# A change to a kernel

A Trainium2 kernel in raw Bass. Each change is traced through the code before it is run; then its result is given, and at the end why.

## The inputs

From the reference program:

~~~python
kernel_name = 'mk_conv_seq_d2_conv_nhwc768_r4_d220d0'
~~~

The reference program's inputs, by name, type and shape:

~~~text
x: float32 [4, 16, 16, 192]
L0_conv_ln1_g: float32 [192]
L0_conv_ln1_b: float32 [192]
L0_conv_qkv_w: float32 [192, 576]
L0_conv_qkv_b: float32 [576]
L0_conv_proj_w: float32 [192, 192]
L0_conv_proj_b: float32 [192]
L0_conv_rel_pos_h: float32 [27, 16]
L0_conv_rel_pos_w: float32 [27, 16]
L0_conv_ln2_g: float32 [192]
L0_conv_ln2_b: float32 [192]
L0_conv_fc1_w: float32 [192, 768]
L0_conv_fc1_b: float32 [768]
L0_conv_fc2_w: float32 [768, 192]
L0_conv_fc2_b: float32 [192]
L1_conv_w1: float32 [2, 8, 24, 24]
L1_conv_b1: float32 [2, 8, 24]
L1_conv_w2: float32 [2, 8, 24, 24]
L1_conv_b2: float32 [2, 8, 24]
~~~

## The kernel

This version passes the check below. Parts that the changes do not touch are left out, as marked.

~~~python
from contextlib import ExitStack
import concourse.bass as bass
from concourse import mybir
import numpy as np
F32 = mybir.dt.float32
F32R = mybir.dt.float32r
ALU = mybir.AluOpType
ACT = mybir.ActivationFunctionType
AX = mybir.AxisListType
B, H, W, C = 4, 16, 16, 192
NH, HD, WS = 12, 16, 14
MLP = 768
EPS = 1e-6
CF = C // 2
NT = B * H * W // 128
HH = NH // 2
WIN = WS * WS
HWIN = WIN // 2
GC = B * WIN
QB, QR, QN = GC, GC + 128, GC + 256
PADB = (WS - 2) * WS
PADR = WS * (WS - 2) + (WS - 2) * 2
KB, KPB = GC, GC + 112
KR = KPB + PADB
KPR = KR + 128
KN = KPR + PADR
BIG = 1e30
NB = 8
BS = C // NB
SHRINK = 0.01
NW = 9
CAS = C + 2
# ... lines 33 to 39 left out
    def key(col, kh, kw):
        for part in range(2):
            k[64 + 2 * kh + part, col] = 1
            k[96 + 2 * kw + part, col] = 1
# ... lines 44 to 67 left out
            n += 1
    n = KPR
    for kh in range(WS):
        for kw in range(2, WS):
            key(n, kh, kw)
            n += 1
    for kh in range(2, WS):
        for kw in range(2):
            key(n, kh, kw)
            k[124, n] = -BIG
            n += 1
    t["qrows"], t["krows"] = q, k
    w = np.arange(W)
    tw = np.zeros((W, 8, 2))
    tw[:, 0, 0] = 1
    tw[:, 0, 1] = np.cos(np.pi * w)
    for j in range(1, 8):
        tw[:, j, 0] = np.cos(2 * np.pi * j * w / W)
        tw[:, j, 1] = np.sin(2 * np.pi * j * w / W)
    fw = np.zeros((8, W, 8, 2, 8))
    for h in range(8):
        fw[h, :, :, :, h] = tw
    kept = [0, 8] + list(range(1, 8))
    flip = np.zeros((8, W, NW, 8))
    for h in range(8):
        for v, f in enumerate(kept):
            flip[h, (-f) % W, v, 7 - h] = 1
    t["fw"] = np.concatenate([fw.reshape(128, 128), flip.reshape(128, NW * 8)], 1)
    c, f = np.meshgrid(np.arange(C), np.arange(CAS) % C, indexing="ij")
    a = 2 * np.pi * ((c * f) % C) / C
    t["cas"] = (np.cos(a) - np.sin(a)).reshape(2, CF, CAS).transpose(1, 0, 2)
    b, h = np.meshgrid(np.arange(B), np.arange(H), indexing="ij")
    b, h = b.ravel(), h.ravel()
    u = (h + 9) % H
    g = 2 * np.pi * ((b[:, None] * b[None] * 4 + h[:, None] * u[None]) % 16) / 16
    cg, sg = np.cos(g), np.sin(g)
    z = np.zeros((64, 64))
    t["fg"] = np.concatenate([np.block([[cg, z], [z, cg]]), np.block([[-sg, z], [z, -sg]]),
                              np.concatenate([cg, -sg]), np.concatenate([-sg, -cg])], 1)
    cg, sg = cg.T, sg.T
    t["ig"] = np.concatenate([np.block([[cg, z], [z, cg]]), np.block([[-sg, z], [z, -sg]]),
                              np.block([[cg, cg], [-sg, sg]]), np.block([[-sg, -sg], [-cg, cg]])], 1)
    for name, m in (("iw14", 14), ("iw8", 8)):
        iw = np.zeros((NW, m, 8, 2, m))
        for v, f in enumerate(kept):
            for x in range(m):
                iw[v, x, :, :, x] = tw[f]
        t[name] = iw.reshape(NW * m, 16 * m)
    return {n: np.ascontiguousarray(v, np.float32) for n, v in t.items()}
def bank_order():
    count, place = [0] * 8, {}
    def add(key, bank):
        place[key] = (bank, count[bank])
        count[bank] += 1
    turn = [0]
    def rotate(keys):
        for key in keys:
            add(key, turn[0] % 8)
            turn[0] += 1
    rotate([("hT", bp, f) for bp in range(2) for f in range(2)])
    rotate([("relp", a) for a in range(2)])
    rotate([("q", 0, g) for g in range(3)])
    rotate([("k", 0, g) for g in range(3)])
    rotate([("rel", 0, a, p) for a in range(2) for p in range(2)])
    rotate([("v", n) for n in range(6)])
    beside = [("q", 1, g) for g in range(3)] + [("k", 1, g) for g in range(3)]
    beside += [("rel", 1, a, p) for a in range(2) for p in range(2)]
    for i, key in enumerate(beside):
        add(key, 2 + i % 4)
    for h in range(NH):
        for u in range(6):
            add(("S", h, u), (0, 1, 7)[(6 * h + u) % 3])
            add(("E", h, u), (2, 3, 5)[(6 * h + u) % 3])
        add(("pvg", h), 4)
    for n in range(1, NH + 3):
        if n <= NH:
            add(("mx", n - 1), 6)
        if n >= 4 and n % 2 == 0:
            add(("pvw", n // 2 - 2), 6)
        if n == NH + 1:
            add("f1c", 6)
    for n in range(2):
        for u in range(2):
            add(("eT", u, n), u)
    add(("wT", 0), 0)
    turn[0] = 1
    rotate([("wT", 1), ("eT", 0, 2), ("eT", 1, 2)])
    rotate([("oT", f, bp) for bp in (2, 0, 1) for f in range(2)])
    rotate([("pr", n) for n in range(4)])
    rotate(["w2T", "b2w", "w2p"])
    rotate([("mT", 0, f) for f in range(2)])
    rotate([("f1", 0, m) for m in range(5)])
    rotate([("mT", 1, f) for f in range(2)])
    rotate([("f1", 0, 5)] + [("f1", 1, m) for m in range(6)])
    rotate([("f2", n) for n in range(4)])
    rotate([("fa", n, f) for n in range(4) for f in range(2)])
    rotate([("fb", n) for n in range(4)])
    rotate([("fc", f, p) for f in range(2) for p in range(2)])
    rotate([("m1", f, x, p) for p in range(2) for f in range(2) for x in range(2)])
    rotate([("m2", n) for n in range(3)])
    rotate([("ia", f, n) for n in range(3) for f in range(2)])
    rotate([("ib", n) for n in range(4)])
    rotate([("ic", n) for n in range(4)])
    return place
def build(nc, a):
    place = bank_order()
    ctx = ExitStack()
    with ctx:
        def sb(name, shape, dt=F32):
            return ctx.enter_context(nc.sbuf_tensor(name, shape, dt))
        def sem(name):
            return ctx.enter_context(nc.semaphore(name))
        bank = [ctx.enter_context(nc.psum_tensor(f"bank{i}", [128, 512], F32)) for i in range(8)]
        bank_full = [sem(f"bank_full{i}") for i in range(8)]
        bank_free = [sem(f"bank_free{i}") for i in range(8)]
        def ps(key):
            return bank[place[key][0]]
        def filled(key):
            return bank_full[place[key][0]]
        def emptied(key):
            return bank_free[place[key][0]]
        def is_full(key):
            return bank_full[place[key][0]], place[key][1] + 1
        def is_read(key):
            return bank_free[place[key][0]], place[key][1] + 1
        def is_free(key):
            return bank_free[place[key][0]], place[key][1]
        ident = sb("ident", [128, 128])
        mask6 = sb("mask6", [CF, HH])
        xt = sb("xt", [128, NT, C])
        ln1 = sb("ln1", [CF, 2, 2])
        ln2 = sb("ln2", [CF, 2, 2])
        bqkv = sb("bqkv", [CF, 6])
        bk4 = sb("bk4", [CF, 2])
        bv = sb("bv", [128, C])
        pb = sb("pb", [128, C])
        f2b = sb("f2b", [128, C])
        f1b = sb("f1b", [128, 6])
        gelu_warm = sb("gelu_warm", [128, 1])
        f1s = sb("f1s", [128, 6])
        stats = sb("stats", [128, 2, NT, 6])
        mv = sb("mv", [128, 2, NT, 2])
        veps = sb("veps", [128, 2, NT])
        mhalf = sb("mhalf", [128, NT])
        rstd = sb("rstd", [128, 2, NT])
        wproj = sb("wproj", [CF, 2, C])
        with ExitStack() as early:
            wqkv = early.enter_context(nc.sbuf_tensor("wqkv", [CF, 2, 3 * C], F32))
            relpos = early.enter_context(nc.sbuf_tensor("relpos", [2 * WS - 1, 2, HH, HD], F32))
        wf1 = sb("wf1", [CF, 2, 2, MLP], F32R)
        wf2 = sb("wf2", [128, 6, C])
        half4 = sb("half4", [CF, NB // 2])
        w12 = sb("w12", [CF, 2, 2, 2, BS])
        b1c = sb("b1c", [CF, 2, 2])
        b20c = sb("b20c", [CF, 2])
        b2r = sb("b2r", [128, 2, C])
        NOP, NOK = 4, 5
        Q_STEPS = [(0, 0), (0, 1), (0, 2)]
        K_STEPS = [(0, 3), (0, 4), (0, 5)]
        R_STEPS = [(1, 0), (1, 1), (1, 2), (1, 3)]
        W_STEPS = [(8, 3), (9, 3), (10, 3), (11, 3)]
        B_STEPS = [(NH + 1, u) for u in range(6)]
        AHEAD = 2
        negmax = sb("negmax", [128, 2, 10])
        negmax2 = sb("negmax2", [128, 2, 20])
        maxg = sb("maxg", [16, 2, HWIN], F32R)
        maxw = sb("maxw", [4, 2, 128], F32R)
        def raw(t):
            return t.bitcast(F32)
        ARENA = 33440
        arena = sb("arena", [128, ARENA])
        with ExitStack() as scores:
            qop = scores.enter_context(nc.sbuf_tensor("qop", [128, NOP, QN], F32R))
            kop = scores.enter_context(nc.sbuf_tensor("kop", [128, NOK, KN], F32R))
        with ExitStack() as mlp:
            h2t = mlp.enter_context(nc.sbuf_tensor("h2t", [CF, 2, 2, 1024], F32R))
        later = sb("later", [128, NOP * QN + NOK * KN])
        def layout(*items, at=0):
            views = []
            for rows, dims, dt in items:
                n = int(np.prod(dims))
                v = arena[0:rows, at:at + n]
                if dt is not F32:
                    v = v.bitcast(dt)
                names = "abcdefg"[:len(dims)]
                if len(dims) > 1:
                    v = v.rearrange(f"p ({' '.join(names)}) -> p {' '.join(names)}",
                                    **{names[i]: dims[i] for i in range(len(dims))})
                views.append(v)
                at += n
            assert at <= ARENA, at
            return views
        (relc, q2, k2, relw, qf, h1t, vaug, ev, evw) = layout(
            (84, (2, 2, 2, QN), F32R),
            (CF, (2, 2, QN), F32R),
            (CF, (2, 2, KN), F32R),
            (CF, (2, WS, 84), F32),
            (CF, (2, 1024), F32),
            (CF, (2, QN), F32),
            (128, (11, NH, 32), F32),
            (128, (NH, WIN), F32),
            (128, (NH // 2, 128), F32))
        relw_at = 2 * 2 * 2 * QN + 2 * 2 * QN + 2 * 2 * KN
        vaug_at = relw_at + 2 * WS * 84 + 2 * 1024 + 2 * QN
        ev_end = vaug_at + 11 * NH * 32 + NH * WIN + NH // 2 * 128
        pg, = layout((HWIN, (B, 2 * WIN), F32), at=ev_end)
        pwb, pwr = layout(
            (112, (2, 3 * 128), F32),
            (128, (2, 3 * 128), F32), at=vaug_at - 2 * QN)
        xn_at = vaug_at + 11 * NH * 32
        wf1_raw, = layout((CF, (2, MLP), F32))
        xn = arena[:, xn_at:xn_at + NT * C].rearrange("p (t c) -> p t c", t=NT)
        rows_at = xn_at + NT * C
        rows_k = arena[64:128, rows_at:rows_at + KN]
        rows_q = arena[64:128, rows_at + KN:rows_at + KN + QN]
        x1_at = 2 * MLP + 2 * 1024
        gl_at = x1_at + 3 * NT * C
        on, onw, rden, rdenw = layout(
            (HWIN, (2, B, C), F32),
            (128, (2, C), F32),
            (HWIN, (2, NH, B), F32),
            (128, (NH, 2), F32), at=gl_at + 6 * 1024)
        ot, x1, x1b, x1n, gl = layout(
            (CF, (2, 1024), F32),
            (128, (NT, C), F32),
            (128, (NT, C), F32),
            (128, (NT, C), F32),
            (128, (6, 1024), F32), at=2 * MLP)
        fw, cas, fg, ig, iw14, iw8 = layout(
            (128, (200,), F32), (CF, (2, CAS), F32), (128, (384,), F32), (128, (512,), F32),
            (NW * 14, (224,), F32), (NW * 8, (128,), F32), at=relw_at)
        wsum, wbd, w2t, wps, wab, bsum, bs = layout(
            (CF, (2, 2, 2, BS), F32),
            (CF, (2, 2, 2, CF), F32),
            (CF, (2, 2, CF), F32),
            (CF, (2, CF), F32),
            (CF, (2, 2, CF), F32),
            (128, (C,), F32),
            (128, (C,), F32), at=relw_at + 200 + 2 * CAS + 384 + 512 + 224 + 128)
        def over(at, rows, a, b):
            return later[0:rows, at:at + a * b].rearrange("p (a b) -> p a b", a=a)
# ... lines 309 to 377 left out
        GROUPS = [(0, 2 * WIN), (2 * WIN, 4 * WIN), (GC, QN)]
        def win(t, piece, b0, nb):
            if piece == "G":
                return t[:, b0 * WIN:(b0 + nb) * WIN].rearrange("p (b h w) -> p b h w", b=nb, h=WS)
            if piece == "B":
                return t[:, QB + b0 * 28:QB + (b0 + nb) * 28].rearrange("p (b h w) -> p b h w", b=nb, h=2)
            return t[:, QR + b0 * 32:QR + (b0 + nb) * 32].rearrange("p (b h w) -> p b h w", b=nb, h=H)
        def nat(t, piece, nb):
            v = t.rearrange("p (b h w) -> p b h w", b=nb, h=H)
            return {"G": v[:, :, 0:WS, 0:WS], "B": v[:, :, WS:H, 0:WS], "R": v[:, :, :, WS:W]}[piece]
# ... lines 388 to 419 left out
            def second_product_over(h):
                sp.wait_ge(*is_full(("E", h, 4)))
                sp.wait_ge(*is_full(("E", h, 5)))
            def load_q(h):
                f, j = h // HH, h % HH
                if h >= NOP:
                    second_product_over(h - NOP)
                for g in range(3):
                    sp.wait_ge(*is_read(("q", f, g)))
                for part in range(2):
                    src = q2[HD * j:HD * (j + 1), f, part, None, :].to_broadcast([HD, 2, QN])
                    sp.dma_start(raw(qop[32 * part:32 * part + 32, h % NOP]), raw(src)).then_inc(q_loaded[h % NOP], 16)
            def load_k(h):
                f, j = h // HH, h % HH
                if h >= NOK:
                    second_product_over(h - NOK)
                for g in range(3):
                    sp.wait_ge(*is_read(("k", f, g)))
                sp.wait_ge(k_padded, 2 * (f + 1))
                for copy in range(2):
                    sp.dma_start(raw(kop[32 * copy:32 * copy + 32, h % NOK]),
                                 raw(k2[HD * j:HD * (j + 1), f])).then_inc(k_loaded[h % NOK], 16)
            def load_maxima(h):
                sp.wait_ge(*is_read(("mx", h)))
                sp.dma_start(raw(qop[126:128, h % NOP, 0:GC]), raw(maxg[:, h % 2])).then_inc(maxg_loaded[h % 2], 16)
                sp.dma_start(raw(qop[126:128, h % NOP, QB:QN]), raw(maxw[:, h % 2])).then_inc(maxw_loaded[h % 2], 16)
# ... lines 446 to 481 left out
        def _(pool):
# ... lines 483 to 494 left out
            def halves(row):
                return row.rearrange("n o -> (n o)").rearrange("(f p) -> p f", p=CF)
            later_inputs = (
                    (pb[:], a["proj_b"].partition_broadcast(128)),
                    (f2b[:], a["fc2_b"].partition_broadcast(128)),
                    (f1b[:], a["fc1_b"].rearrange("(m p) -> p m", p=128)),
                    (ln2[:, :, 0], a["ln2_g"].rearrange("(f p) -> p f", p=CF)),
                    (ln2[:, :, 1], a["ln2_b"].rearrange("(f p) -> p f", p=CF)),
# ... lines 503 to 514 left out
            def pad_k(f):
                pool.wait_ge(*is_read(("k", f, 2)))
                for at, n in ((KPB + 16, PADB - 16), (KPR, PADR)):
                    nc.gpsimd.tensor_copy(k2[:, f, :, at:at + n],
                                          k2[:, f, :, KPB:KPB + 1].to_broadcast([CF, 2, n])).then_inc(k_padded, 1)
# ... lines 520 to 544 left out
            for t in range(NT):
                nc.gpsimd.tensor_tensor(xt[:, t], xt[:, t], pb[:], ALU.add).then_inc(xpb_done, 1)
            for i in range(2):
                nc.gpsimd.tensor_tensor(wsum[:, i, 0], w12[:, i, 0], w12[:, i, 1], ALU.add).then_inc(wsum_done, 1)
                nc.gpsimd.tensor_tensor(wsum[:, i, 1], w12[:, i, 0], w12[:, i, 1], ALU.subtract).then_inc(wsum_done, 1)
            pool.wait_ge(wsum_done, 4)
# ... lines 551 to 556 left out
            pool.wait_ge(wbd_done, 4)
            nc.gpsimd.tensor_tensor(wps[:], wbd[:, 1, 0], wbd[:, 1, 1], ALU.add).then_inc(wps_done, 1)
            nc.gpsimd.tensor_tensor(bsum, b2r[:, 0], b2r[:, 1], ALU.add).then_inc(bsum_done, 1)
            for i in range(2):
                pool.wait_ge(veps_done, 3 + i)
                nc.gpsimd.tensor_tensor(rstd[:, 1, 4 * i:4 * i + 4], veps[:, 1, 4 * i:4 * i + 4],
                                        mhalf[:, 0:4], ALU.pow).then_inc(rstd_done, 1)
            for n in range(4):
                pool.wait_ge(*is_read(("pr", n)))
                for t in (2 * n, 2 * n + 1):
                    nc.gpsimd.tensor_tensor(x1b[:, t], x1[:, t], f2b[:], ALU.add).then_inc(x1b_done, 1)
        def normalised(eng, key, f, bp, into):
            eng.wait_ge(*is_full(key))
            for piece in "GBR":
                ins = into(win(h1t[:, f], piece, 2 * bp, 2), nat(ps(key)[0:CF, :], piece, 2))
            ins.then_inc(emptied(key), 1)
        def outputs_read(eng, copy, f, bp):
            key = ("oT", f, bp)
            eng.wait_ge(*is_full(key))
            if bp < 2:
                ins = copy(nat(ot[:, f, 512 * bp:512 * bp + 512], "G", 2),
                           ps(key)[0:CF, 0:2 * WIN].rearrange("p (b h w) -> p b h w", b=2, h=WS))
            else:
                copy(nat(ot[:, f], "B", B), ps(key)[0:CF, 0:112].rearrange("p (b h w) -> p b h w", b=B, h=2))
                ins = copy(nat(ot[:, f], "R", B),
                           ps(key)[0:CF, 128:256].rearrange("p (b h w) -> p b h w", b=B, h=H))
            ins.then_inc(emptied(key), 1)
        def fa_read(eng, copy, n, f):
            key = ("fa", n, f)
            eng.wait_ge(*is_full(key))
            src = ps(key)[0:CF, 0:400].rearrange("p (t m) -> p t m", t=2)
            dst = ya[:, f].rearrange("p (m g) -> p m g", m=16)[:, :, 16 * n:16 * n + 16]
            copy(dst.rearrange("p m (t h) -> p t m h", t=2),
                 src[:, :, 0:128].rearrange("p t (m h) -> p t m h", m=16))
            dst = an[:, f].rearrange("p (v g) -> p v g", v=NW)[:, :, 16 * n:16 * n + 16]
            copy(dst.rearrange("p v (t h) -> p t v h", t=2),
                 src[:, :, 128:200].rearrange("p t (v h) -> p t v h", v=NW)).then_inc(emptied(key), 1)
        def ia_read(eng, copy, n, f):
            key = ("ia", f, n)
            eng.wait_ge(*is_full(key))
            dst = iv[:, f].rearrange("p (m g) -> p m g", m=16)
            if n < 2:
                copy(dst[:, :, 28 * n:28 * n + 28].rearrange("p m (t g) -> p t m g", t=2),
                     ps(key)[0:CF, 0:448].rearrange("p (t m g) -> p t m g", t=2, m=16)).then_inc(emptied(key), 1)
            else:
                copy(dst[:, :, 56:64],
                     ps(key)[0:CF, 0:128].rearrange("p (m g) -> p m g", m=16)).then_inc(emptied(key), 1)
        def pair(key):
            return ps(key)[:, 0:2 * CAS].rearrange("p (j c) -> p j c", j=2)
        def k_places(key, f, g, part):
            c0, c1 = GROUPS[g]
            src = ps(key)[0:CF, 0:c1 - c0]
            if g < 2:
                return k2[:, f, part, c0:c1], src
            dst = k2[:, f, part, KB:KB + 2 * (KR - KB)].rearrange("p (g c) -> p g c", g=2)[:, :, 0:128]
            return dst, src.rearrange("p (g c) -> p g c", g=2)
        @block.scalar
        def _(act):
# ... lines 615 to 630 left out
            def rel_high(f, axis, p):
                key = ("rel", f, axis, p)
                act.wait_ge(*is_full(key))
                for src, dst in rel_pieces(axis, ps(key)[0:84, :], p, relc[:, f, axis, 0]):
                    ins = nc.scalar.copy(dst, src)
                ins.then_inc(r_high, 1)
# ... lines 637 to 651 left out
            def k_high_part(f, g):
                key = ("k", f, g)
                act.wait_ge(*is_full(key))
                dst, src = k_places(key, f, g, 0)
                nc.scalar.activation(dst, src, ACT.Identity, bias=bk4[:, f:f + 1]).then_inc(k_high, 1)
# ... lines 657 to 662 left out
            for n in range(NH + 3):
                m = n - 2
                for u in range(6):
                    if (n, u) in Q_STEPS:
                        q_high_part(1, Q_STEPS.index((n, u)))
                    if (n, u) in K_STEPS:
                        k_high_part(1, K_STEPS.index((n, u)))
                    if (n, u) in R_STEPS:
                        rel_high(1, *divmod(R_STEPS.index((n, u)), 2))
                    if (n, u) in W_STEPS:
                        c, x = divmod(W_STEPS.index((n, u)), 2)
                        act.wait_ge(wf1_in, 16 * (2 * c + x + 1))
                        act.wait_ge(late_in, 15 * 16)
# ... lines 676 to 712 left out
            def h2_high_part(bp):
                for f in range(2):
                    key = ("mT", bp, f)
                    act.wait_ge(*is_full(key))
                    nc.scalar.copy(h2t[:, 0, f, 512 * bp:512 * bp + 512], ps(key)[0:CF, :]).then_inc(h2_high, 1)
            h2_high_part(0)
            act.wait_ge(*is_read("f1c"))
            for n in range(2):
                for m in range(6):
# ... lines 722 to 725 left out
                    nc.scalar.activation(gl[:, m, 512 * n:512 * n + 512], ps(key)[:, :], ACT.Gelu,
                                         bias=f1s[:, m:m + 1]).then_inc(emptied(key), 1)
            for n in range(4):
                fa_read(act, nc.scalar.copy, n, 0)
# ... lines 730 to 748 left out
        def _(dve):
            def pair_stats(ln, i, src):
                for t in (2 * i, 2 * i + 1):
                    ins = nc.vector.bn_stats(stats[:, ln, t], src[:, t])
                ins.then_inc(stats_done, 1)
            def mean_and_variance(ln, i):
                dve.wait_ge(stats_done, 4 * ln + 2 * i + 2)
                for t in range(4 * i, 4 * i + 4):
                    ins = nc.vector.bn_aggr(mv[:, ln, t], stats[:, ln, t])
                ins.then_inc(mean_done, 1)
                dve.wait_ge(mean_done, 2 * ln + i + 1)
                nc.vector.tensor_scalar(veps[:, ln, 4 * i:4 * i + 4], mv[:, ln, 4 * i:4 * i + 4, 1], EPS, None,
                                        ALU.add).then_inc(veps_done, 1)
            nc.vector.memset(vaug[:, :, :, HD:2 * HD], 1.0).then_inc(ones_set, 1)
            for i in range(4):
# ... lines 764 to 780 left out
            for bp in range(2):
                normalised(dve, ("hT", bp, 1), 1, bp, lambda dst, src: nc.vector.tensor_scalar(
                    dst, src, ln1[:, 1, 0:1], ln1[:, 1, 1:2], ALU.mult, ALU.add))
            dve.wait_ge(rel_in, 48)
            for ax in range(2):
# ... lines 786 to 794 left out
            def rel_low(f, axis, p):
                key = ("rel", f, axis, p)
                dve.wait_ge(r_high, 4 * f + 2 * axis + p + 1)
                part = ps(key)[0:84, :]
                for (src, low), (_, high) in zip(rel_pieces(axis, part, p, relc[:, f, axis, 1]),
                                                 rel_pieces(axis, part, p, relc[:, f, axis, 0])):
                    ins = nc.vector.tensor_tensor(low, src, high.bitcast(F32), ALU.subtract)
                ins.then_inc(emptied(key), 1)
            def q_low(f, g):
                key, (c0, c1) = ("q", f, g), GROUPS[g]
                dve.wait_ge(q_high, 3 * f + g + 1)
                nc.vector.scalar_tensor_tensor(q2[:, f, 1, c0:c1], ps(key)[0:CF, 0:c1 - c0], bqkv[:, f:f + 1],
                                               q2[:, f, 0, c0:c1].bitcast(F32), ALU.add,
                                               ALU.subtract).then_inc(emptied(key), 1)
            def k_low(f, g):
                key = ("k", f, g)
                dve.wait_ge(k_high, 3 * f + g + 1)
                dst, src = k_places(key, f, g, 1)
                high, _ = k_places(key, f, g, 0)
                nc.vector.scalar_tensor_tensor(dst, src, bk4[:, f:f + 1], high.bitcast(F32), ALU.add,
                                               ALU.subtract).then_inc(emptied(key), 1)
            for g in range(3):
                q_low(0, g)
            for g in range(3):
                k_low(0, g)
            for n in range(4):
                rel_low(0, *divmod(n, 2))
            dve.wait_ge(bv_in, 16)
            nc.vector.tensor_copy(vaug[0:96, 10, :, 0:HD],
                                  bv[0:96].rearrange("p (h d) -> p h d", h=NH)).then_inc(v_padded, 1)
            def values(n):
                key = ("v", n)
                dve.wait_ge(*is_full(key))
                rows, tiles = (HWIN, 2) if n < 4 else ((112, 1), (128, 1))[n - 4]
                t = 2 * n if n < 4 else 4 + n
                nc.vector.tensor_tensor(
                    vaug[0:rows, t:t + tiles, :, 0:HD],
                    ps(key)[0:rows, 0:tiles * C].rearrange("p (t h d) -> p t h d", t=tiles, h=NH),
                    bv[0:rows, None].to_broadcast([rows, tiles, C]).rearrange("p t (h d) -> p t h d", h=NH),
                    ALU.add).then_inc(emptied(key), 1)
            recips = [0]
            def over_sums(key, src, rd, dst):
                dve.wait_ge(*is_full(key))
                nc.vector.reciprocal(rd, src[:, :, :, HD]).then_inc(rden_done, 1)
                recips[0] += 1
                dve.wait_ge(rden_done, recips[0])
                nc.vector.tensor_tensor(dst, src[:, :, :, 0:HD], rd[:, :, :, None].to_broadcast(list(dst.shape)),
                                        ALU.mult).then_inc(emptied(key), 1)
            def tokens_g(u, n):
                key = ("eT", u, n)
                over_sums(key, ps(key)[0:HWIN, :].rearrange("p (h b d) -> p h b d", h=4, b=B),
                          rden[:, u, 4 * n:4 * n + 4],
                          on[:, u].rearrange("p b (h d) -> p h b d", h=NH)[:, 4 * n:4 * n + 4])
            def tokens_w(n):
                key, hs = ("wT", n), (8, 4)[n]
                over_sums(key, ps(key)[:, 0:64 * hs].rearrange("p (h g d) -> p h g d", h=hs, g=2),
                          rdenw[:, 8 * n:8 * n + hs],
                          onw.rearrange("p g (h d) -> p h g d", h=NH)[:, 8 * n:8 * n + hs])
            dve.wait_ge(set_up, 5)
            for n in range(6):
                values(n)
            for n in range(NH + 3):
                for u in range(6):
                    if n < NH:
                        key = ("S", n, u)
                        dve.wait_ge(*is_full(key))
                        if u == 0 and n >= 2:
                            dve.wait_ge(max_split, n - 1)
                        rows, cols, width, at = (HWIN, 2, WIN, 2 * u) if u < 4 else (
                            (128, 1, KR - KB, 8), (128, 1, KN - KR, 9))[u - 4]
                        nc.vector.tensor_reduce(negmax[0:rows, n % 2, at:at + cols],
                                                ps(key)[0:rows, 0:cols * width].rearrange("p (t k) -> p t k", t=cols),
                                                AX.X, ALU.max, negate=True).then_inc(emptied(key), 1)
                    if (n, u) in Q_STEPS:
                        q_low(1, Q_STEPS.index((n, u)))
                    if (n, u) in K_STEPS:
                        k_low(1, K_STEPS.index((n, u)))
                    if (n, u) in R_STEPS:
                        rel_low(1, *divmod(R_STEPS.index((n, u)), 2))
                    if (n, u) in W_STEPS:
                        c, x = divmod(W_STEPS.index((n, u)), 2)
                        dve.wait_ge(wf1_high, W_STEPS.index((n, u)) + 1)
                        cols = slice(MLP // 2 * x, MLP // 2 * (x + 1))
                        nc.vector.scalar_tensor_tensor(wf1[:, 1, c, cols], wf1_raw[:, c, cols], ln2[:, c, 0:1],
                                                       wf1[:, 0, c, cols].bitcast(F32), ALU.mult,
                                                       ALU.subtract).then_inc(wf1_split, 1)
                    if (n, u) == (NH + 2, 0):
                        dve.wait_ge(*is_full("f1c"))
                        nc.vector.tensor_tensor(f1s[:], ps("f1c")[:, 0:6], f1b[:], ALU.add).then_inc(emptied("f1c"), 1)
                    if u == 3 and 4 <= n <= NH + 2 and n % 2 == 0:
                        i = (n - 4) // 2
                        key = ("pvw", i)
                        dve.wait_ge(*is_full(key))
                        nc.vector.tensor_copy(evw[:, i], ps(key)[:, 0:128]).then_inc(emptied(key), 1)
                    if n in (NH, NH + 1) and u in (2, 4):
                        tokens_g(u // 2 - 1, n - NH)
                    if n == NH + 1 and u == 5:
                        tokens_w(0)
                if n < NH:
                    dve.wait_ge(*is_read(("S", n, 4)))
                    dve.wait_ge(*is_read(("S", n, 5)))
                    if n >= 2:
                        dve.wait_ge(*is_full(("mx", n - 2)))
                    whole, parts = negmax[:, n % 2], negmax2[:, n % 2]
                    nc.vector.tensor_copy(parts[:, 0:8].bitcast(F32R), whole[:, 0:8])
                    nc.vector.tensor_copy(parts[:, 16:18].bitcast(F32R), whole[:, 8:10]).then_inc(max_high, 1)
                    dve.wait_ge(max_high, n + 1)
                    nc.vector.tensor_tensor(parts[:, 8:16], whole[:, 0:8], parts[:, 0:8], ALU.subtract)
                    nc.vector.tensor_tensor(parts[:, 18:20], whole[:, 8:10], parts[:, 16:18],
                                            ALU.subtract).then_inc(max_split, 1)
            tokens_w(1)
            for u in range(2):
                tokens_g(u, 2)
            for bp in (2, 0, 1):
                outputs_read(dve, nc.vector.tensor_copy, 1, bp)
            dve.wait_ge(xpb_done, NT)
            def residual(n):
                key = ("pr", n)
                dve.wait_ge(*is_full(key))
                nc.vector.tensor_tensor(x1[:, 2 * n:2 * n + 2], ps(key)[:, 0:2 * C].rearrange("p (t c) -> p t c", t=2),
                                        xt[:, 2 * n:2 * n + 2], ALU.add).then_inc(emptied(key), 1)
            def x1_normalised(i):
                dve.wait_ge(rstd_done, 3 + i)
                for t in range(4 * i, 4 * i + 4):
                    ins = nc.vector.tensor_scalar(x1n[:, t], x1[:, t], mv[:, 1, t, 0:1], rstd[:, 1, t:t + 1],
                                                  ALU.subtract, ALU.mult)
                ins.then_inc(x1n_done, 1)
            def h2_low_part(bp):
                for f in range(2):
                    key = ("mT", bp, f)
                    dve.wait_ge(h2_high, 2 * bp + f + 1)
                    nc.vector.tensor_tensor(h2t[:, 1, f, 512 * bp:512 * bp + 512], ps(key)[0:CF, :],
                                            h2t[:, 0, f, 512 * bp:512 * bp + 512].bitcast(F32),
                                            ALU.subtract).then_inc(emptied(key), 1)
            for n in range(2):
                residual(n)
                dve.wait_ge(*is_read(("pr", n)))
                pair_stats(1, n, x1)
            mean_and_variance(1, 0)
            residual(2)
            x1_normalised(0)
            residual(3)
            dve.wait_ge(late_in, 15 * 16)
            h2_low_part(0)
            dve.wait_ge(*is_full("w2p"))
            dve.wait_ge(wps_done, 1)
            nc.vector.tensor_tensor(wab[:, 0], ps("w2p")[0:CF, 0:2 * CF].rearrange("p (f c) -> p f c", f=2),
                                    wbd[:, 1, 0], ALU.add)
            nc.vector.tensor_tensor(wab[:, 1], ps("w2p")[0:CF, 2 * CF:4 * CF].rearrange("p (f c) -> p f c", f=2),
                                    wps[:], ALU.add).then_inc(emptied("w2p"), 1)
            dve.wait_ge(*is_full("b2w"))
            dve.wait_ge(bsum_done, 1)
            nc.vector.tensor_tensor(bs, ps("b2w")[:, 0:C], bsum, ALU.add).then_inc(emptied("b2w"), 1)
            for n in range(2, 4):
                dve.wait_ge(*is_read(("pr", n)))
                pair_stats(1, n, x1)
            mean_and_variance(1, 1)
            x1_normalised(1)
            h2_low_part(1)
            dve.wait_ge(x1b_done, NT)
            for n in range(4):
                key = ("f2", n)
                dve.wait_ge(*is_full(key))
                nc.vector.tensor_tensor(y[:, 2 * n:2 * n + 2], ps(key)[:, 0:2 * C].rearrange("p (t c) -> p t c", t=2),
                                        x1b[:, 2 * n:2 * n + 2], ALU.add).then_inc(emptied(key), 1)
            for n in range(4):
                fa_read(dve, nc.vector.tensor_copy, n, 1)
            for n in range(4):
                key = ("fb", n)
                dve.wait_ge(fb_kept, n + 1)
                nc.vector.tensor_copy(fbf[:, 2 * n:2 * n + 2], pair(key)[:, :, C:0:-1]).then_inc(emptied(key), 1)
            for f in range(2):
                for p, (c0, c1) in enumerate(((0, 512), (512, 576))):
                    key = ("fc", f, p)
                    dve.wait_ge(*is_full(key))
                    nc.vector.tensor_copy(dk[:, f, c0:c1], ps(key)[0:CF, 0:c1 - c0]).then_inc(emptied(key), 1)
            for n in range(3):
                key = ("m2", n)
                dve.wait_ge(*is_full(key))
                rows, tiles = (126, 2) if n < 2 else (72, 1)
                t = slice(2 * n, 2 * n + tiles)
                nc.vector.tensor_tensor(sm[0:rows, t], ps(key)[0:rows, 0:tiles * C].rearrange("p (t c) -> p t c", t=tiles),
                                        bs[0:rows, None].to_broadcast([rows, tiles, C]), ALU.add).then_inc(emptied(key), 1)
                dve.wait_ge(*is_read(key))
                nc.vector.tensor_scalar(sc[0:rows, t], sm[0:rows, t], -SHRINK, SHRINK, ALU.max,
                                        ALU.min).then_inc(clipped, 1)
                dve.wait_ge(clipped, n + 1)
                nc.vector.tensor_tensor(ss[0:rows, t], sm[0:rows, t], sc[0:rows, t], ALU.subtract).then_inc(shrunk, 1)
            for n in range(3):
                ia_read(dve, nc.vector.tensor_copy, n, 1)
            for n in (1, 3):
                key = ("ib", n)
                dve.wait_ge(*is_full(key))
                nc.vector.tensor_copy(ibq[:, 2 * n:2 * n + 2], pair(key)).then_inc(emptied(key), 1)
            dve.wait_ge(y2_in, 3 * 16)
            for n in range(4):
                key = ("ic", n)
                dve.wait_ge(*is_full(key))
                nc.vector.scalar_tensor_tensor(res[:, 2 * n:2 * n + 2],
                                               ps(key)[:, 0:2 * C].rearrange("p (t c) -> p t c", t=2),
                                               1.0 / (B * H * W * C), y2[:, 2 * n:2 * n + 2], ALU.mult,
                                               ALU.add).then_inc(emptied(key), 1)
        @block.tensor
        def _(pe):
            mm = nc.tensor.matmul
            pe.wait_ge(small_in, 48)
            for bp in range(2):
                pe.wait_ge(xn_done, bp + 1)
                for f in range(2):
                    key = ("hT", bp, f)
                    for t in range(4):
                        ins = nc.tensor.transpose(ps(key)[0:CF, 128 * t:128 * t + 128],
                                                  xn[:, 4 * bp + t, CF * f:CF * f + CF], ident[:])
                    ins.then_inc(filled(key), 1)
# ... lines 1009 to 1015 left out
            def rel(f, axis, p):
                pe.wait_ge(q_high, 3 * (f + 1))
                pe.wait_ge(*is_read(("relp", axis)))
                qb = qf[:, f].rearrange("p (b h w) -> p b h w", b=B, h=H)
                key = ("rel", f, axis, p)
                pe.wait_ge(*is_free(key))
                for i in range(8):
                    r = 8 * p + i
                    rhs = qb[:, :, r, :] if axis == 0 else qb[:, :, :, r]
                    ins = mm(ps(key)[0:84, 64 * i:64 * i + 64], relw[:, axis, r % WS], rhs, start=True, stop=True)
                ins.then_inc(filled(key), 1)
            def values(n):
                key = ("v", n)
                pe.wait_ge(*is_free(key))
                spans = [(HWIN * (2 * n + t), HWIN) for t in range(2)] if n < 4 else [((QB, 112), (QR, 128))[n - 4]]
                for t, (c0, rows) in enumerate(spans):
                    for c in range(2):
                        ins = mm(ps(key)[0:rows, C * t:C * t + C], h1t[:, c, c0:c0 + rows], wqkv[:, c, 2 * C:3 * C],
                                 start=c == 0, stop=c == 1)
                ins.then_inc(filled(key), 1)
            def product(name, f, g):
                key, (c0, c1), x = (name, f, g), GROUPS[g], "qk".index(name)
                pe.wait_ge(*is_free(key))
                if name == "k":
                    pe.wait_ge(k_scaled, 3)
                for c in range(2):
                    pe.wait_ge(*is_read(("hT", min(g, 1), c)))
                for c in range(2):
                    ins = mm(ps(key)[0:CF, 0:c1 - c0], wqkv[:, c, C * x + CF * f:C * x + CF * f + CF],
                             h1t[:, c, c0:c1], start=c == 0, stop=c == 1)
                ins.then_inc(filled(key), 1)
# ... lines 1047 to 1051 left out
            for n in range(6):
                values(n)
            def bias_through_fc1(m):
                if m == 0:
                    pe.wait_ge(wf1_in, 64)
                    pe.wait_ge(late_in, 15 * 16)
                    pe.wait_ge(*is_free("f1c"))
                for c in range(2):
                    ins = mm(ps("f1c")[:, m:m + 1], wf1_raw[:, c, 128 * m:128 * m + 128], ln2[:, c, 1:2],
                             start=c == 0, stop=c == 1)
                if m == 5:
                    ins.then_inc(filled("f1c"), 1)
            def maxima(h):
                o = h % NOP
# ... lines 1066 to 1092 left out
                    if u < 4:
                        chunks = [(WIN * u + HWIN * c, HWIN, WIN * c) for c in range(2)]
                        rhs = qop[:, o, WIN * u:WIN * u + WIN]
                    elif u == 4:
                        chunks = [(KB, 112, 0), (KPB, 84, 128), (KPB + 84, 84, 256)]
                        rhs = qop[:, o, QB:QB + 128]
                    else:
                        chunks = [(KR, 128, 0), (KPR, 96, 128), (KPR + 96, 96, 256)]
                        rhs = qop[:, o, QR:QR + 128]
                    n = rhs.shape[1]
                    for c0, rows, at in chunks:
                        ins = mm(ps(key)[0:rows, at:at + n], kop[:, h % NOK, c0:c0 + rows], rhs, start=True, stop=True)
                    ins.then_inc(filled(key), 1)
                    yield
            def values_g(h, c):
                key = ("pvg", h)
                if c == 0:
                    if h == 0:
                        pe.wait_ge(*is_read(("v", 5)))
                        pe.wait_ge(ones_set, 1)
                    pe.wait_ge(*is_free(key))
                    pe.wait_ge(*is_read(("E", h, 2)))
                    pe.wait_ge(*is_read(("E", h, 3)))
                for b in range(B):
                    ins = mm(ps(key)[32 * b:32 * b + 32, 0:WIN], vaug[0:HWIN, 2 * b + c, h],
                             pg[:, b, WIN * c:WIN * c + WIN], start=c == 0, stop=c == 1)
                if c == 1:
                    ins.then_inc(filled(key), 1)
            def values_w(i):
                key = ("pvw", i)
                pe.wait_ge(*is_free(key))
                pe.wait_ge(*is_read(("E", 2 * i + 1, 4)))
                pe.wait_ge(*is_read(("E", 2 * i + 1, 5)))
                for c in range(3):
                    for e in range(2):
                        for g, (src, own, pad) in enumerate(((pwb, 112, 84), (pwr, 128, 96))):
                            rows, tile = (own, 8 + g) if c == 0 else (pad, 10)
                            q0 = 32 * (2 * e + g)
                            ins = mm(ps(key)[q0:q0 + 32, 0:128], vaug[0:rows, tile, 2 * i + e],
                                     src[0:rows, e, 128 * c:128 * c + 128], start=c == 0, stop=c == 2)
                ins.then_inc(filled(key), 1)
            def max_rows(h):
                key = ("mx", h)
                pe.wait_ge(*is_free(key))
                pe.wait_ge(max_split, h + 1)
                nc.tensor.transpose(ps(key)[0:16, 0:HWIN], negmax2[0:HWIN, h % 2, 0:16], ident[0:HWIN, 0:HWIN])
                nc.tensor.transpose(ps(key)[0:4, 128:256], negmax2[:, h % 2, 16:20], ident[:]).then_inc(filled(key), 1)
            def tokens_g(u, n):
                key = ("eT", u, n)
                pe.wait_ge(*is_free(key))
                pe.wait_ge(*is_read(("pvg", 4 * n + 3)))
                for i in range(4):
                    ins = nc.tensor.transpose(ps(key)[0:HWIN, 128 * i:128 * i + 128],
                                              ev[:, 4 * n + i, HWIN * u:HWIN * u + HWIN], ident[:])
                ins.then_inc(filled(key), 1)
            def tokens_w(n):
                key, pairs = ("wT", n), (range(0, 4), range(4, 6))[n]
                pe.wait_ge(*is_free(key))
                pe.wait_ge(*is_read(("pvw", pairs[-1])))
                for i, p in enumerate(pairs):
                    ins = nc.tensor.transpose(ps(key)[:, 128 * i:128 * i + 128], evw[:, p], ident[:])
                ins.then_inc(filled(key), 1)
            pe.wait_ge(v_padded, 1)
            pe.wait_ge(rows_set, 2)
            pe.wait_ge(rows_copied, 16 * (NOP + NOK - 2))
            for n in range(NH + 3):
                m = n - 2
                first = maxima(n) if n < NH else None
                second = shifted(m) if 0 <= m < NH else None
                for u in range(6):
                    if first:
                        next(first)
                    if (n, u) in Q_STEPS:
                        product("q", 1, Q_STEPS.index((n, u)))
                    if (n, u) in K_STEPS:
                        product("k", 1, K_STEPS.index((n, u)))
                    if (n, u) in R_STEPS:
                        rel(1, *divmod(R_STEPS.index((n, u)), 2))
                    if (n, u) in B_STEPS:
                        bias_through_fc1(u)
                    if second:
                        next(second)
                    if u == 0 and second and m >= 1:
                        values_g(m - 1, 1)
                    if u == 0 and 1 <= n <= NH:
                        max_rows(n - 1)
                    if u == 3 and m >= 2 and m % 2 == 0:
                        values_w(m // 2 - 1)
                    if u == 5 and second:
                        values_g(m, 0)
                    if n in (NH, NH + 1) and u in (2, 4):
                        tokens_g(u // 2 - 1, n - NH)
                    if n == NH + 1 and u == 5:
                        tokens_w(0)
                if m == NH - 1:
                    values_g(m, 1)
            tokens_w(1)
            for u in range(2):
                tokens_g(u, 2)
            for bp in (2, 0, 1):
                for f in range(2):
                    key = ("oT", f, bp)
                    pe.wait_ge(*is_free(key))
                    for k in (("eT", 0, 2), ("eT", 1, 2)) if bp < 2 else (("wT", 0), ("wT", 1)):
                        pe.wait_ge(*is_read(k))
                    for i in range(4 if bp < 2 else 2):
                        if bp < 2:
                            b, u = 2 * bp + i // 2, i % 2
                            ins = nc.tensor.transpose(ps(key)[0:CF, HWIN * i:HWIN * i + HWIN],
                                                      on[:, u, b, CF * f:CF * f + CF], ident[0:HWIN, 0:HWIN])
                        else:
                            ins = nc.tensor.transpose(ps(key)[0:CF, 128 * i:128 * i + 128],
                                                      onw[:, i, CF * f:CF * f + CF], ident[:])
                    ins.then_inc(filled(key), 1)
            pe.wait_ge(late_in, 15 * 16)
            pe.wait_ge(weights_in, 32)
            for n in range(4):
                key = ("pr", n)
                pe.wait_ge(*is_free(key))
                for f in range(2):
                    pe.wait_ge(*is_read(("oT", f, 2)))
                    pe.wait_ge(*is_read(("oT", f, n // 2)))
                for t in range(2):
                    for c in range(2):
                        ins = mm(ps(key)[:, C * t:C * t + C], ot[:, c, 128 * (2 * n + t):128 * (2 * n + t) + 128],
                                 wproj[:, c], start=c == 0, stop=c == 1)
                ins.then_inc(filled(key), 1)
            pe.wait_ge(wbd_done, 4)
            pe.wait_ge(*is_free("w2T"))
            for i in range(4):
                ins = nc.tensor.transpose(ps("w2T")[0:CF, CF * i:CF * i + CF], wbd[:, 1, i // 2, i % 2],
                                          ident[0:CF, 0:CF])
            ins.then_inc(filled("w2T"), 1)
            pe.wait_ge(*is_free("b2w"))
            for f in range(2):
                ins = mm(ps("b2w")[:, CF * f:CF * f + CF], b20c[:, f:f + 1].to_broadcast([CF, 128]), wbd[:, 1, 1, f],
                         start=True, stop=True)
            ins.then_inc(filled("b2w"), 1)
            pe.wait_ge(*is_free("w2p"))
            pe.wait_ge(*is_read("w2T"))
            for i in range(4):
                ins = mm(ps("w2p")[0:CF, CF * i:CF * i + CF], w2t[:, i // 2, i % 2], wbd[:, 1, 1, i % 2],
                         start=True, stop=True)
            ins.then_inc(filled("w2p"), 1)
            def normalised_t(bp):
                pe.wait_ge(x1n_done, bp + 1)
                for f in range(2):
                    key = ("mT", bp, f)
                    pe.wait_ge(*is_free(key))
                    for t in range(4):
                        ins = nc.tensor.transpose(ps(key)[0:CF, 128 * t:128 * t + 128],
                                                  x1n[:, 4 * bp + t, CF * f:CF * f + CF], ident[:])
                    ins.then_inc(filled(key), 1)
            def hidden(n, ms):
                for m in ms:
                    key = ("f1", n, m)
                    pe.wait_ge(*is_free(key))
                    for i, (x, w, c) in enumerate(((0, 0, 0), (0, 1, 0), (0, 0, 1), (0, 1, 1), (1, 0, 0), (1, 0, 1))):
                        if x == 0:
                            pe.wait_ge(h2_high, 2 * n + c + 1)
                        else:
                            pe.wait_ge(*is_read(("mT", n, c)))
                        ins = mm(ps(key)[:, :], wf1[:, w, c, 128 * m:128 * m + 128],
                                 h2t[:, x, c, 512 * n:512 * n + 512], start=i == 0, stop=i == 5)
                    ins.then_inc(filled(key), 1)
            pe.wait_ge(wf1_split, len(W_STEPS))
            normalised_t(0)
            hidden(0, range(0, 5))
            normalised_t(1)
            hidden(0, range(5, 6))
            hidden(1, range(0, 6))
            for n in range(4):
                key = ("f2", n)
                pe.wait_ge(*is_free(key))
                for m in range(6):
                    pe.wait_ge(*is_read(("f1", n // 2, m)))
# ... lines 1269 to 1316 left out
                        def tiles(t):
                            return t[:, :, 28 * p:28 * p + 28].rearrange("p v (t g) -> p t v g", t=2)
# ... lines 1319 to 1375 left out
_INS = {"x": "x", "L0_conv_ln1_g": "ln1_g", "L0_conv_ln1_b": "ln1_b", "L0_conv_qkv_w": "qkv_w",
# ... lines 1377 to 1380 left out
def kernel(**inputs):
# ... lines 1382 to 1386 left out
    for name, v in {**given, **tables()}.items():
        arrays[f"in_{name}"] = v
        aps[name] = nc.dram_tensor(f"in_{name}", v.shape, mybir.dt.from_np(v.dtype), kind="ExternalInput").ap()
    aps["scratch"] = nc.dram_tensor("scratch", (B, H, W, C), F32, kind="Internal").ap()
    aps["out"] = nc.dram_tensor("out_dram", (B, H, W, C), F32, kind="ExternalOutput").ap()
# ... lines 1392 to 1395 left out
~~~

## The check

Each version is built for the chip and then run in the instruction-level simulator with its race detector on. The run must end, and the outputs must be finite and agree with the reference within bounds. A version can fail by a data race, a semaphore race, a deadlock, NaN or inf, wrong values, a read of memory that it has not written, or a refusal by the build. The simulator fills memory that was never written with NaN and refuses most reads of bytes that still belong to an earlier tile. The race detector takes semaphore waits and drains, with what follows from them, as order. Queue order serves between TensorE's matmuls and transposes, except in the row-tile case below; on another engine it does not order a compute instruction's write after an earlier compute instruction's read, whatever the distance. It also counts as data races, when nothing orders them, two engines on one PSUM bank and 32-partition quadrant, reads included; two matmuls from different row tiles of one tiling mode into one bank and quadrant; and two Pool instructions in which different Q7 cores both read or both write the same 16 partitions, the cores being counted from each operand's start partition. A wait on an engine's compute instruction covers its earlier compute instructions. Most reads of SBUF or PSUM bytes last written under another tensor's name are refused, padding included.

## Change 1, to the kernel above

~~~diff
--- before.py
+++ after.py
@@ -144,8 +144,7 @@
             add(("mx", n - 1), 6)
         if n >= 4 and n % 2 == 0:
             add(("pvw", n // 2 - 2), 6)
-        if n == NH + 1:
-            add("f1c", 6)
+    add("f1c", 7)
     for n in range(2):
         for u in range(2):
             add(("eT", u, n), u)
@@ -226,7 +225,7 @@
         K_STEPS = [(0, 3), (0, 4), (0, 5)]
         R_STEPS = [(1, 0), (1, 1), (1, 2), (1, 3)]
         W_STEPS = [(8, 3), (9, 3), (10, 3), (11, 3)]
-        B_STEPS = [(NH + 1, u) for u in range(6)]
+        B_STEPS = [(NH, 1), (NH, 5), (NH + 1, 1), (NH + 1, 5), (NH + 2, 3)]
         AHEAD = 2
         negmax = sb("negmax", [128, 2, 10])
         negmax2 = sb("negmax2", [128, 2, 20])
@@ -878,9 +877,6 @@
                         nc.vector.scalar_tensor_tensor(wf1[:, 1, c, cols], wf1_raw[:, c, cols], ln2[:, c, 0:1],
                                                        wf1[:, 0, c, cols].bitcast(F32), ALU.mult,
                                                        ALU.subtract).then_inc(wf1_split, 1)
-                    if (n, u) == (NH + 2, 0):
-                        dve.wait_ge(*is_full("f1c"))
-                        nc.vector.tensor_tensor(f1s[:], ps("f1c")[:, 0:6], f1b[:], ALU.add).then_inc(emptied("f1c"), 1)
                     if u == 3 and 4 <= n <= NH + 2 and n % 2 == 0:
                         i = (n - 4) // 2
                         key = ("pvw", i)
@@ -902,6 +898,8 @@
                     nc.vector.tensor_tensor(parts[:, 8:16], whole[:, 0:8], parts[:, 0:8], ALU.subtract)
                     nc.vector.tensor_tensor(parts[:, 18:20], whole[:, 8:10], parts[:, 16:18],
                                             ALU.subtract).then_inc(max_split, 1)
+            dve.wait_ge(*is_full("f1c"))
+            nc.vector.tensor_tensor(f1s[:], ps("f1c")[:, 0:6], f1b[:], ALU.add).then_inc(emptied("f1c"), 1)
             tokens_w(1)
             for u in range(2):
                 tokens_g(u, 2)
@@ -1169,7 +1167,7 @@
                     if (n, u) in R_STEPS:
                         rel(1, *divmod(R_STEPS.index((n, u)), 2))
                     if (n, u) in B_STEPS:
-                        bias_through_fc1(u)
+                        bias_through_fc1(B_STEPS.index((n, u)))
                     if second:
                         next(second)
                     if u == 0 and second and m >= 1:
@@ -1186,6 +1184,7 @@
                         tokens_w(0)
                 if m == NH - 1:
                     values_g(m, 1)
+            bias_through_fc1(5)
             tokens_w(1)
             for u in range(2):
                 tokens_g(u, 2)
~~~

### Trace

1. The hunks in order.
   - `bank_order`: `f1c` leaves bank 6, where it was added at n == NH+1. It becomes one key in bank 7, added after the whole per-head loop.
   - `B_STEPS`: six slots at n = 13 become five: (12,1), (12,5), (13,1), (13,5), (14,3).
   - Vector loop: the `f1c` wait and the `f1s` add at (14,0) are removed.
   - Vector, after the loop: the same two lines are placed before `tokens_w(1)`.
   - Tensor loop: the argument becomes `B_STEPS.index((n, u))`.
   - Tensor, after the loop: `bias_through_fc1(5)` is added before `tokens_w(1)`.

2. Bank 7 by hand. `add(("S", h, u), (0, 1, 7)[(6 * h + u) % 3])` gives bank 7 for u = 2 and u = 5 of every head, so 24 uses, the last being S(11,5). E goes to banks 2, 3, 5, `pvg` to 4, `mx` and `pvw` to 6, and the first `eT` keys and wT(0) to 0 and 1. `turn[0] = 1` is set explicitly, so wT(1), eT(0,2), eT(1,2) stay on 1, 2, 3. The `oT` keys go to 4, 5, 6, 7, 0, 1, making oT(1,0) the next bank 7 user. The table order is S(11,5), `f1c`, oT(1,0).

3. Does TensorE issue in that order? S(11,5) comes from `first = maxima(n) if n < NH`, at n = 11. Bias index 0 is at (12,1). Index 5 follows the loop and carries `ins.then_inc(filled("f1c"), 1)`. oT(1,0) comes after `tokens_w(1)` and `tokens_g(u, 2)`. The fills of bank 7 therefore match the table counts.

4. Bank 6 after the removal. The old tail was mx(11), pvw(4), `f1c`, pvw(5); the new one is mx(11), pvw(4), pvw(5), then oT(0,0). TensorE issues `max_rows(11)` at (12,0), `values_w(4)` at (12,3) where m = 10, and `values_w(5)` at (14,3) where m = 12. VectorE empties pvw(4) at (12,3) and pvw(5) at (14,3). Every count comes from `place`, so the waits shift by one with the removed increments, and no stale constant remains.

5. Are all six columns written? The loop runs n = 0 to 14 and u = 0 to 5, so (14,3) is visited. `second` is None there, but the bias branch is outside that test. The calls have m = 0, 1, 2, 3, 4, then 5 after the loop. Each writes column m on all 128 partitions with `start=c == 0, stop=c == 1`. VectorE reads `ps("f1c")[:, 0:6]`, so every byte read has been written.

6. Does spreading the calls break an accumulation? The Trainium skill's PSUM page says that a first matmul clears the written-bits of its whole bank in the quadrants it writes, without clearing data. Each column's two matmuls are adjacent in one call, so no group is open when the next start comes. The matmuls interleaved from other helpers are in other banks: `values_g` holds its open group in bank 4 and `values_w` works in bank 6. Finished columns keep their data.

7. Could TensorE write bank 7 while VectorE still reduces S(11,5)? For m == 0 `pe.wait_ge(*is_free("f1c"))` waits for the count of all earlier bank 7 uses. S(11,5) is emptied by the `tensor_reduce` at VectorE's (11,5). The wait covers this reduction and, on the same engine, the earlier ones. The later calls m = 1 to 5 have no wait, but no other bank 7 key lies between them. The collision closes.

8. Could the earlier wait at (12,1) deadlock? It needs VectorE past (11,5). Around there VectorE waits for S fills at n = 11, for `max_split`, and for `wf1_high` at (11,3). At the end of n = 11 it needs mx(9), which TensorE issues at (10,0). None of these needs TensorE at n = 12 or beyond. `wf1_in` at 64 and `late_in` at 240 are also waited for by ScalarE in `W_STEPS`, at n = 8 to 11; the last, (11,3), has c = 1 and x = 1 and needs the full 64. VectorE's (11,3) needs that ScalarE step, and S(11,5) follows it, so the free-wait already implies these arrivals. There is no new cycle.

9. VectorE's moved wait. At (14,3) it needs pvw(5), issued by TensorE at (14,3); after the loop it needs `f1c`. TensorE reaches `bias_through_fc1(5)` after `values_w(5)` without any wait on `f1s`. VectorE then empties `f1c`, and oT(1,0)'s `is_free` waits for it. Both engines advance.

10. Operands of the moved add. `f1b` arrives among `later_inputs`, and VectorE has no direct wait in front of the add. TensorE waited for `late_in` 240 at m == 0, and VectorE waits for TensorE's fill, so the arrival follows. `f1s` is its own tensor. Its reader, the Gelu on ScalarE, sits behind `act.wait_ge(*is_read("f1c"))`, which now resolves to bank 7.

11. Can that ScalarE wait be met by a different increment? The bank_free[7] value after S(11,5) is raised next only by the `f1s` add, since oT(1,0) is filled only after its free-wait. `outputs_read` for f = 1 and the `b2w` reader come still later in the chain. The value is therefore reached by one increment alone.

12. Did anything rely on VectorE's old wait at (14,0)? After it came the pvw(5) copy, with its own `is_full` on a later TensorE instruction, then `tokens_w(1)`, with its own. The new wait covers TensorE through the end of the loop, more than the old one. `max_split` and `max_high` occur only for n < NH.

13. Is `wf1_raw` still intact for m = 5? It takes arena words 0 to 1536 on 96 partitions. `ot` starts at 2*MLP = 1536 and `x1` at 3584, so the printed writers near the loop's end miss it. `outputs_read` also follows transposes issued after m = 5. The layouts and the queue code in lines 309 to 377 and 446 to 481 are left out, so any later reuse of these words cannot be checked; the printed lines show none before `f1c` is full. `ln2` has its own tensor.

14. Are there row-tile conflicts? All bias matmuls use contraction 96 from partition 0 and 128 outputs, one position in the array. The preceding S matmuls in bank 7 are complete and read, and the following oT transposes wait for the read. No other matmul meets them there.

15. Weighing: no fault survives. The riskiest access is the first bias matmul at (12,1) into bank 7, shared with the S scores; `pe.wait_ge(*is_free("f1c"))` orders it after the last reduction, and the bank stays private until oT(1,0). The remaining doubt is in the omitted lines. The forecast is a pass.

Verdict before the run: it passes the check (chance of passing: 92 in 100).

### Result

The version passed the check.

## Why change 1 passed

A near version deadlocked:

~~~text
DeadlockException: Deadlock detected!
simulate(): machine quiescent with 19 timeline(s) still parked — deadlock:
  core 0 I-1405: parked on SemWait { wait: SyncWait { sync_type: semaphore, id: 107, ant_name: Some("bank_full7"), wait_mode: sem_ge_imm, wait_value: Some(28), wait_reg: None }, receive_overhead_ns: 7 }
  core 0 I-2598: parked on SemWait { wait: SyncWait { sync_type: semaphore, id: 115, ant_name: Some("bank_free7"), wait_mode: sem_ge_imm, wait_value: Some(27), wait_reg: None }, receive_overhead_ns: 12 }
[cut]
~~~

From that version to this one:

~~~diff
--- before.py
+++ after.py
@@ -899,4 +899,6 @@
                     nc.vector.tensor_tensor(parts[:, 18:20], whole[:, 8:10], parts[:, 16:18],
                                             ALU.subtract).then_inc(max_split, 1)
+            dve.wait_ge(*is_full("f1c"))
+            nc.vector.tensor_tensor(f1s[:], ps("f1c")[:, 0:6], f1b[:], ALU.add).then_inc(emptied("f1c"), 1)
             tokens_w(1)
             for u in range(2):
@@ -923,6 +925,4 @@
                                             h2t[:, 0, f, 512 * bp:512 * bp + 512].bitcast(F32),
                                             ALU.subtract).then_inc(emptied(key), 1)
-            dve.wait_ge(*is_full("f1c"))
-            nc.vector.tensor_tensor(f1s[:], ps("f1c")[:, 0:6], f1b[:], ALU.add).then_inc(emptied("f1c"), 1)
             for n in range(2):
                 residual(n)
~~~

The easiest place to break is bank 7's hand-over from `f1c` to the next user.

Recounted from `bank_order`, bank 7 serves q(0,1), rel(0,1,1), 24 S keys, then `f1c` as use 26 (from 0) and oT(1,0) as use 27. TensorE may fill oT(1,0) only after `pe.wait_ge(*is_free(key))`, that is bank_free7 at 27, which the `f1s` add raises. VectorE's `outputs_read` for f = 1, bp = 0 waits for bank_full7 at 28.

The near version put the `f1s` add after the three `outputs_read` calls. VectorE then waited for 28 before raising the count to 27, and TensorE waited for 27 before making 28. The message shows exactly these values, "bank_full7" 28 and "bank_free7" 27; it names no engine, but the code fits VectorE and TensorE.

This version has `dve.wait_ge(*is_full("f1c"))` and its add before `tokens_w(1)`, ahead of every `outputs_read`, and TensorE issues `bias_through_fc1(5)` without needing that add. The cycle cannot form. At the other end, `pe.wait_ge(*is_free("f1c"))` holds the first bias matmul until S(11,5) is reduced.

The rule comes from the code: each bank's consumer must release it in the order of `bank_order`.

On a chip. No chip run of this version is shown, and a pass in the simulator leaves that open.

The trace in hindsight. The forecast was right. Step 9 decided it: VectorE empties `f1c` after the loop and oT(1,0) waits for that. Step 9 did not spell out that `outputs_read` must come later on VectorE; step 11 said only that it and the `b2w` reader "come still later in the chain".

Step 12 overstates: "`max_split` and `max_high` occur only for n < NH". TensorE's `max_rows(11)` waits for `max_split` at 12 at (12,0), where n = NH. The words hold for VectorE alone, and nothing hangs on the difference.

The other counts stand: 24 S uses, the (12,1) to (14,3) slots, 64 for `wf1_in`, words 1536 and 3584. Step 13's doubt about reuse of `wf1_raw` rested on left-out lines; the pass shows no fault there in the simulator.

To carry over. When a result moves to a PSUM bank with a fixed use order, check on each engine that its reader comes before every wait for that bank's next user, as well as that the writer waits for the previous one.
